# A change to a kernel

A Trainium2 kernel in raw Bass. Each change is traced through the code before it is run; then its result is given, and at the end why.

## The inputs

The reference program's inputs, by name, type and shape:

~~~text
x: float32 [32, 32, 256]
cond_2048: float32 [32, 256]
L0_cond_W_ih: float32 [256, 768]
L0_cond_W_hh: float32 [256, 768]
L0_cond_b_ih: float32 [768]
L0_cond_b_hh: float32 [768]
L0_ffn_w_router: float32 [256, 128]
L0_ffn_w_gate: float32 [256, 1024]
L0_ffn_w_up: float32 [256, 1024]
L0_ffn_w_down: float32 [128, 256]
L0_ffn_amplitudes: float32 [128, 8, 2]
L0_ffn_expert_scale: float32 [128]
L0_ffn_shared_w_gate: float32 [256, 256]
L0_ffn_shared_w_up: float32 [256, 256]
L0_ffn_shared_w_down: float32 [256, 256]
~~~

## The kernel

This version passes the check below. Parts that the changes do not touch are left out, as marked.

~~~python
from contextlib import ExitStack
import concourse.bass as bass
from concourse import mybir
F32 = mybir.dt.float32
F32R = mybir.dt.float32r
BF16 = mybir.dt.bfloat16
ALU = mybir.AluOpType
ACT = mybir.ActivationFunctionType
B, T, D = 32, 32, 256
P = 128
Q = 32
NJ = P // Q
FJ = D // NJ
KB = D // P
TC = P // B
NC = T // TC
E, K, I = 128, 8, 128
TOPK, EPS = 4, 1e-8
UW = 256
NU = K * I // UW + 1
RING = 2
NB = 3
LOWEST, HIGHEST = -3.0e38, 3.0e38
FIRST = 2
HN, R, Z, IN = 0, FJ, 2 * FJ, 3 * FJ
HALF = 3 * FJ
GI = 2 * HALF + FJ
WARM = 30
def build(nc, x, cond, w_ih, w_hh, b_ih, b_hh, w_router, w_gate, w_up, w_down, amplitudes, expert_scale,
          sw_gate, sw_up, sw_down, out):
    with ExitStack() as ctx:
        def sb(name, shape, dt=F32):
            return ctx.enter_context(nc.sbuf_tensor(name, shape, dt))
        def bank(name):
            return ctx.enter_context(nc.psum_tensor(name, [P, 512], F32))
        def sem(name):
            return ctx.enter_context(nc.semaphore(name))
# ... lines 38 to 88 left out
        p1 = sb("p1", [P, 2, UW])
# ... lines 90 to 102 left out
        emT = sb("emT", [P, P])
        coef = sb("coef", [P, 2, K])
        qc = sb("qc", [P, K * I])
        half = sb("half", [P, 4 * I])
        quarter = sb("quarter", [P, 2 * I])
        mixed = sb("mixed", [P, I])
        dhi = sb("dhi", [P, 2, 3, P], F32R)
        dlo = sb("dlo", [P, 2, 3, P], F32R)
        ot = sb("ot", [P, 2, D])
        gates = [bank("gates0"), bank("gates1")]
        unit_bank = [bank(f"unit{n}") for n in range(NB)]
        route = bank("route")
        turned = bank("turned")
        down = bank("down")
        gi_bank = [turned, down]
        LOGITS, EMT, COEF = slice(0, 2 * E), slice(2 * E, 3 * E), slice(3 * E, 3 * E + K)
        last_turned, last_down = gates[1], gates[0]
        ld_bias = sem("ld_bias")
        ld_wih = [sem(f"ld_wih{s}") for s in range(KB)]
        ld_whh = [sem(f"ld_whh{s}") for s in range(KB)]
        ld_h0 = sem("ld_h0")
        ld_x0 = sem("ld_x0")
        ld_x1 = sem("ld_x1")
        ld_x2 = sem("ld_x2")
        ld_xtok = sem("ld_xtok")
        ld_mix = sem("ld_mix")
        ld_routed = [sem(f"ld_routed{s}") for s in range(KB)]
        ld_shared = [sem(f"ld_shared{s}") for s in range(KB)]
        ld_router = sem("ld_router")
        ld_down = sem("ld_down")
# ... lines 133 to 166 left out
        logits_ready = sem("logits_ready")
        unit_ready = sem("unit_ready")
        th_ready = sem("th_ready")
        p1_ready = sem("p1_ready")
        q_ready = sem("q_ready")
        topk_step = sem("topk_step")
        ex_ready = sem("ex_ready")
        emT_turned = sem("emT_turned")
        emT_ready = sem("emT_ready")
        coef_psum = sem("coef_psum")
        coef_ready = sem("coef_ready")
        pool_mix = sem("pool_mix")
        turned_ready = sem("turned_ready")
        dhi_ready = sem("dhi_ready")
        dlo_ready = sem("dlo_ready")
        down_ready = sem("down_ready")
        out_ready = sem("out_ready")
        stored = [sem("stored0"), sem("stored1")]
        TOPK_STEPS = 7
        PIECES = [(0, 0), (1, 0), (0, 1), (1, 1), (2, 0), (2, 1), (3, 0), (3, 1), (4, 0), (4, 1)]
        EARLY = 5
        LAST = NC - 1
        block = ctx.enter_context(nc.Block())
        def rows(w, s):
            return w.rearrange("(j s c) n -> s j c n", j=NJ, s=KB)[s]
        def gi_slot(n, a):
            early = {(FIRST, 0): (0, 1), (FIRST, 1): (0, 2), (FIRST + 1, 0): (0, 3), (FIRST + 1, 1): (1, 3)}
            return early.get((n, a), (n - 2, a))
        def gi_index(n, a):
            return 2 * (n - FIRST) + a
        def gi_due(c, k):
            return [(n, a) for n in range(FIRST, NC) for a in range(2) if gi_slot(n, a) == (c, k)]
        def x_due(c, k):
            early = {FIRST: (0, 0), FIRST + 1: (0, 2)}
            return [n for n in range(FIRST, NC) if early.get(n, (n - 3, 1)) == (c, k)]
        def after(c, k):
            return (c, k - 1) if k else (c - 1, TC - 1)
        def unit_order(p):
            return list(range(NU)) if p < NC - 1 else [NU - 1] + list(range(NU - 1))
        def load_x(queue, t0, t1, loaded):
            for j in range(NJ):
                queue.dma_start(xj[Q * j:Q * (j + 1), t0:t1, :], x[:, t0:t1, FJ * j:FJ * (j + 1)]).then_inc(loaded, 16)
        @block.sync
        def _(sp):
            sp.dma_start(wih[:, 0, :], rows(w_ih, 0)).then_inc(ld_wih[0], 16)
            load_x(sp, 0, TC, ld_x0)
            sp.dma_start(wih[:, 1, :], rows(w_ih, 1)).then_inc(ld_wih[1], 16)
            for s in range(KB):
                sp.dma_start(whh[:, s, 0:D], rows(w_hh, s)[:, :, 2 * D:3 * D]).then_inc(ld_whh[s], 16)
                sp.dma_start(whh[:, s, D:3 * D], rows(w_hh, s)[:, :, 0:2 * D]).then_inc(ld_whh[s], 16)
            load_x(sp, TC, 4 * TC, ld_x1)
            for s in range(KB):
                sp.dma_start(rraw[:, s, :], rows(w_router, s)).then_inc(ld_router, 16)
            for g, up, loaded, c0, c1 in ((w_gate, w_up, ld_routed, 0, K * I),
                                          (sw_gate, sw_up, ld_shared, K * I, K * I + 2 * I)):
                for s in range(KB):
                    sp.dma_start(wraw[:, s, 0, c0:c1], rows(g, s)).then_inc(loaded[s], 16)
                    sp.dma_start(wraw[:, s, 1, c0:c1], rows(up, s)).then_inc(loaded[s], 16)
            sp.dma_start(amp[:, :, :], amplitudes).then_inc(ld_mix, 16)
            sp.dma_start(scale_e[:, :], expert_scale.rearrange("(e o) -> e o", o=1)).then_inc(ld_mix, 16)
            load_x(sp, 4 * TC, T, ld_x2)
            sp.dma_start(draw[:, 0, :], w_down).then_inc(ld_down, 16)
            sp.dma_start(draw[:, 1:3, :], sw_down.rearrange("(s p) n -> p s n", p=P)).then_inc(ld_down, 16)
            for t in range(TC):
                sp.dma_start(xtok[Q * t:Q * (t + 1), :, :],
                             x.rearrange("b (c t) d -> t b c d", t=TC)[t]).then_inc(ld_xtok, 16)
            def relayout(n):
                sp.wait_ge(gi_lo, gi_index(n, 1) + 1)
                if n == FIRST:
                    sp.wait_ge(bias_tok_ready, 6)
                if n >= FIRST + RING:
                    sp.wait_ge(pre_ready, TC * (n - RING + 1))
                for j in range(NJ):
                    sp.dma_start(gi[Q * j:Q * (j + 1), n % RING].bitcast(F32), gi_halves[:, n % 2, j].bitcast(F32))\
                        .then_inc(gi_loaded[n % RING], 16)
            def store(p):
                sp.wait_ge(out_ready, p + 1)
                sp.dma_start(out.rearrange("b (c t) d -> c t b d", t=TC)[p], ot[:, p % 2, :]).then_inc(stored[p % 2], 16)
            relayout(FIRST)
            relayout(FIRST + 1)
            for p in range(NC):
                if FIRST + 2 + p < NC:
                    relayout(FIRST + 2 + p)
                store(p)
            for parity in range(2):
                sp.wait_ge(stored[parity], 16 * (NC // 2))
        @block.gpsimd
        def _(pool):
# ... lines 255 to 269 left out
            def halves(t):
                c, k = t // TC, t % TC
                pool.wait_ge(hT_ready, t + 2)
                if k == 0 and c >= 2:
                    pool.wait_ge(unit_ready, NU * (c - 1))
                pool.tensor_copy(hThi[:, c % 2, :, k, :], hT[:, c % 2, :, k, :]).then_inc(hThi_ready, 1)
                pool.wait_ge(hThi_ready, t + 1)
                pool.tensor_tensor(hTlo[:, c % 2, :, k, :], hT[:, c % 2, :, k, :],
                                   hThi[:, c % 2, :, k, :].bitcast(F32), ALU.subtract).then_inc(hTlo_ready, 1)
            def mix_basis(p):
                pool.wait_ge(coef_ready, p + 1)
                pool.wait_ge(q_ready, NU * p + NU - 1)
                pool.tensor_tensor(qc[:, :].rearrange("p (k i) -> p k i", k=K),
                                   q[:, p % 2, :].rearrange("p (k i) -> p k i", k=K),
                                   coef[:, p % 2, :].rearrange("p (k o) -> p k o", o=1).to_broadcast([P, K, I]),
                                   ALU.mult).then_inc(pool_mix, 1)
                pool.wait_ge(pool_mix, 4 * p + 1)
                pool.tensor_tensor(half[:, :], qc[:, 0:4 * I], qc[:, 4 * I:8 * I], ALU.add).then_inc(pool_mix, 1)
                pool.wait_ge(pool_mix, 4 * p + 2)
                pool.tensor_tensor(quarter[:, :], half[:, 0:2 * I], half[:, 2 * I:4 * I], ALU.add)\
                    .then_inc(pool_mix, 1)
                pool.wait_ge(pool_mix, 4 * p + 3)
                if p >= 1:
                    pool.wait_ge(turned_ready, p)
                pool.tensor_tensor(mixed[:, :], quarter[:, 0:I], quarter[:, I:2 * I], ALU.add)\
                    .then_inc(pool_mix, 1)
            def lo_piece(i):
                u, s = PIECES[i]
                cols = slice(UW * u, UW * (u + 1))
                pool.wait_ge(w_hi, i + 2)
                pool.tensor_tensor(wlo[:, s, :, cols], wraw[:, s, :, cols], whi[:, s, :, cols].bitcast(F32),
                                   ALU.subtract).then_inc(w_lo_late, 1)
            def lo_down():
                pool.wait_ge(w_hi, len(PIECES) + 2)
                pool.tensor_tensor(dlo_w[:, :, :], draw[:, :, :], dhi_w[:, :, :].bitcast(F32), ALU.subtract)\
                    .then_inc(w_lo_late, 1)
            def lo_x(n):
                pool.wait_ge(xhi_ready, n - FIRST + 1)
                pool.tensor_tensor(x_lo[:, n % 2].rearrange("p s b t -> p t s b"),
                                   xT[:, TC * n:TC * (n + 1), :].rearrange("p t (s b) -> p t s b", s=KB),
                                   x_hi[:, n % 2].bitcast(F32).rearrange("p s b t -> p t s b"),
                                   ALU.subtract).then_inc(xlo_ready, 1)
            def lo_gi(n, a):
                pool.wait_ge(gi_hi, gi_index(n, a) + 1)
                part = gi_halves[:, n % 2, 2 * a:2 * a + 2]
                pool.tensor_tensor(part[:, :, HALF + R:HALF + IN], part[:, :, HALF + R:HALF + IN].bitcast(F32),
                                   part[:, :, R:IN].bitcast(F32), ALU.subtract).then_inc(gi_lo, 1)
            def lo_bias():
                for n in range(2):
                    pool.wait_ge(bias_tok_ready, 4)
                    pool.tensor_tensor(gi_halves[:, n, :, HALF:HALF + FJ], bias_tok[:, :, HN:HN + FJ],
                                       gi_halves[:, n, :, HN:HN + FJ].bitcast(F32), ALU.subtract)\
                        .then_inc(bias_tok_ready, 1)
            pool.wait_ge(wih_split, 1)
            pool.tensor_tensor(wih_lo[:, 1, :], wih[:, 1, :], wih_hi[:, 1, :].bitcast(F32), ALU.subtract)\
                .then_inc(wih_split, 1)
            for c in range(NC):
                for k in range(TC):
                    halves(TC * c + k)
# ... lines 329 to 335 left out
                        lo_piece(5)
                    if (c, k) == (1, 0):
                        for i in range(6, 9):
                            lo_piece(i)
                    if (c, k) == (1, 1):
                        lo_piece(9)
                    if (c, k) == (1, 2):
                        lo_down()
                    if k == 0 and c >= 2:
                        mix_basis(c - 2)
            mix_basis(LAST - 1)
            scaled = q[:, LAST % 2, :]
            pool.wait_ge(q_ready, NU * LAST + 3)
            pool.tensor_tensor(half[:, 0:2 * I], scaled[:, 0:2 * I], scaled[:, 2 * I:4 * I], ALU.add)\
                .then_inc(tail_mix, 1)
            pool.wait_ge(tail_mix, 1)
            pool.wait_ge(q_ready, NU * LAST + 4)
            pool.tensor_tensor(quarter[:, :], half[:, 0:2 * I], scaled[:, 4 * I:6 * I], ALU.add).then_inc(tail_mix, 1)
        @block.scalar
        def _(act):
            act.wait_ge(const_ready, 8)
            act.activation(ident_r[:, :], ident[:, :], ACT.Copy).then_inc(ident_ready, 1)
            for s in range(KB):
                act.wait_ge(ld_wih[s], 16)
            act.activation(wih_hi[:, :, :], wih[:, :, :], ACT.Copy).then_inc(wih_split, 1)
            def hi_x(n):
                act.wait_ge(x_turned, n)
                if n >= FIRST + 2:
                    act.wait_ge(gi_psum, gi_index(n - 2, 1) + 1)
                act.activation(x_hi[:, n % 2].rearrange("p s b t -> p t s b"),
                               xT[:, TC * n:TC * (n + 1), :].rearrange("p t (s b) -> p t s b", s=KB),
                               ACT.Copy).then_inc(xhi_ready, 1)
            def hi_gi(n, a):
                act.wait_ge(gi_biased, gi_index(n, a) + 1)
                part = gi_halves[:, n % 2, 2 * a:2 * a + 2]
                act.activation(part[:, :, R:IN], part[:, :, HALF + R:HALF + IN].bitcast(F32), ACT.Copy)\
                    .then_inc(gi_hi, 1)
            def copy_bias_tok():
                act.wait_ge(bias_tok_psum, 1)
                for a in range(2):
                    act.activation(bias_tok[:, 2 * a:2 * a + 2, :], gi_bank[a][:, :].rearrange("p (j n) -> p j n", j=2),
                                   ACT.Copy).then_inc(bias_tok_ready, 1)
                act.wait_ge(bias_tok_ready, 2)
                for n in range(2):
                    act.activation(gi_halves[:, n, :, HN:HN + FJ], bias_tok[:, :, HN:HN + FJ], ACT.Copy)\
                        .then_inc(bias_tok_ready, 1)
            def tanh_rz(t):
                act.wait_ge(gates_ready, t + 1)
                act.activation(trz[:, :], gates[t % 2][:, R:R + 2 * FJ], ACT.Tanh, scale=0.5).then_inc(rz_ready, 1)
                act.wait_ge(rz_ready, t + 1)
                act.activation(sc_mul[:, :, 1], trz[:, FJ:2 * FJ], ACT.Copy, bias=0.5, scale=-0.5)\
                    .then_inc(omz_ready, 1)
            def tanh_n(t):
                act.wait_ge(pre_ready, t + 1)
                act.activation(sc_add[:, :, 0], pre[:, :], ACT.Tanh).then_inc(n_ready, 1)
            def hi_router():
                act.wait_ge(ld_router, 16 * KB)
                act.activation(wrouter[:, :, 0, :], rraw[:, :, :], ACT.Copy).then_inc(w_hi, 1)
            def hi_pieces(first, end):
                for u, s in PIECES[first:end]:
                    cols = slice(UW * u, UW * (u + 1))
                    act.wait_ge(ld_routed[s] if u < NU - 1 else ld_shared[s], 16 * 2)
                    act.activation(whi[:, s, :, cols], wraw[:, s, :, cols], ACT.Copy).then_inc(w_hi, 1)
            def hi_down():
                act.wait_ge(ld_down, 32)
                act.activation(dhi_w[:, :, :], draw[:, :, :], ACT.Copy).then_inc(w_hi, 1)
            def tanh_gate(n):
                act.wait_ge(unit_ready, n + 1)
                if n >= 2:
                    act.wait_ge(p1_ready, n - 1)
                act.activation(th[:, n % 2, :], unit_bank[n % NB][:, 0:UW], ACT.Tanh, scale=0.5)\
                    .then_inc(th_ready, 1)
            def softmax_exp(p):
                act.wait_ge(topk_step, TOPK_STEPS * p + 3)
                act.activation(ex[:, :], lx[:, 0:E], ACT.Exp, bias=negmax[:, :], accum_out=exsum[:, :])\
                    .then_inc(ex_ready, 1)
            def copy_emT(p):
                act.wait_ge(emT_turned, p + 1)
                act.activation(emT[:, :], route[:, EMT], ACT.Copy).then_inc(emT_ready, 1)
            def hi_turned(p, source, parts, step):
                act.wait_ge(turned_ready, step)
                if p >= 2:
                    act.wait_ge(down_ready, p - 1)
                act.activation(dhi[:, p % 2, parts, :], source[:, 0:3 * P].rearrange("p (a b) -> p a b", a=3)[:, parts],
                               ACT.Copy).then_inc(dhi_ready, 1)
            def slot(c, k):
                p = c - 1
                def input_shares():
                    for n, a in gi_due(*after(c, k)):
                        hi_gi(n, a)
                    for n in x_due(c, k):
                        hi_x(n)
                if c == 0:
                    if k == 0:
                        copy_bias_tok()
                    if k == 1:
                        hi_router()
                        hi_pieces(0, 2)
                    if k == 2:
                        hi_pieces(2, 4)
                    if k == 3:
                        hi_pieces(4, 6)
                    input_shares()
                    if k == 3:
                        hi_pieces(6, 8)
                elif k == 0:
                    if p >= 1:
                        tanh_gate(NU * p - 1)
                    else:
                        hi_pieces(8, 10)
                    input_shares()
                    softmax_exp(p)
                elif k == 1:
                    tanh_gate(NU * p)
                    if p == 0:
                        hi_down()
                    input_shares()
                elif k == 2:
                    tanh_gate(NU * p + 1)
                    copy_emT(p)
                    if p >= 1:
                        hi_turned(p - 1, turned, slice(0, 3), p)
                    input_shares()
                elif k == 3:
                    tanh_gate(NU * p + 2)
                    tanh_gate(NU * p + 3)
            for c in range(NC):
                for k in range(TC):
                    t = TC * c + k
                    tanh_rz(t)
                    tanh_n(t)
                    slot(c, k)
            tanh_gate(NU * LAST - 1)
            softmax_exp(LAST)
            tanh_gate(NU * LAST)
            copy_emT(LAST)
            tanh_gate(NU * LAST + 1)
            tanh_gate(NU * LAST + 2)
            hi_turned(LAST, last_turned, slice(1, 3), LAST)
            tanh_gate(NU * LAST + 3)
            hi_turned(LAST - 1, turned, slice(0, 3), LAST + 1)
            tanh_gate(NU * LAST + 4)
            hi_turned(LAST, last_turned, slice(0, 1), LAST + 2)
        @block.tensor
        def _(pe):
            def x_part(t):
                g = gates[t % 2]
                if t == TC:
                    pe.wait_ge(x_turned, 2)
                for j in range(NJ):
                    which, bias = (pick4[:, j, :], bsum[:, 0, :]) if t == 0 else \
                        (pick[0:2 * Q + NJ, j, :], bias3[0:2 * Q + NJ, :])
                    pe.matmul(g[Q * j:Q * (j + 1), 0:4 * FJ], which, bias,
                              start=True, stop=False, skip_group_check=True)
# ... lines 490 to 496 left out
            def gi_part(n, a):
# ... lines 498 to 507 left out
                if c >= 3:
                    pe.wait_ge(out_ready if a else dlo_ready, c - 2)
                for s in range(KB):
                    for m, (st, w) in enumerate(((x_hi, wih_hi), (x_hi, wih_lo), (x_lo, wih_hi))):
                        last = pe.matmul(dst[:, :].rearrange("p (j n) -> p j n", j=2)[:, :, R:4 * FJ],
                                         st[:, n % 2, s, :, :].rearrange("p b t -> p (b t)"),
                                         w[:, s, :].rearrange("p (g j c) -> p j g c", g=3, j=NJ)[:, 2 * a:2 * a + 2],
                                         start=(s == 0 and m == 0), stop=(s == KB - 1 and m == 2))
                last.then_inc(gi_psum, 1)
            def bias_for_tokens():
                pe.wait_ge(bias_step, 11)
                for j in range(NJ):
                    last = pe.matmul(gi_bank[j // 2][:, 4 * FJ * (j % 2):4 * FJ * (j % 2 + 1)],
                                     pick_tok[0:2 * Q + NJ, j, :], bias3[0:2 * Q + NJ, :], start=True, stop=True)
                last.then_inc(bias_tok_psum, 1)
            def inject(t):
                n = t // TC
                if t % TC == 0:
                    pe.wait_ge(gi_loaded[n % RING], 16 * NJ * ((n - FIRST) // RING + 1))
                for a in range(2):
                    pe.matmul(gates[t % 2][:, 0:HALF], ident_r[:, :], gi[:, n % RING, t % TC, HALF * a:HALF * (a + 1)],
                              start=(a == 0), stop=False, skip_group_check=True)
            def h_part(t):
                pe.wait_ge(hT_ready, t + 1)
                g = gates[t % 2]
                for s in range(KB):
                    if t == 0:
                        pe.wait_ge(ld_whh[s], 32)
                    for j in range(NJ):
                        st = hT0[:, B * s:B * (s + 1)] if t == 0 else hT[:, (t - 1) // TC % 2, s, (t - 1) % TC, :]
                        last = pe.matmul(g[Q * j:Q * (j + 1), HN:HN + 3 * FJ], st,
                                         whh[:, s, :].rearrange("p (g j c) -> p j g c", g=3, j=NJ)[:, j],
                                         start=False, stop=(s == KB - 1), skip_group_check=True)
                last.then_inc(gates_ready, 1)
            def three(dst, p, cols, blocks):
                for s in blocks:
                    for n, (st, w) in enumerate(((hThi, whi), (hThi, wlo), (hTlo, whi))):
                        last = pe.matmul(dst, st[:, p % 2, s, :, :].rearrange("p t b -> p (t b)"), w[:, s, :, cols],
                                         start=(s == 0 and n == 0), stop=(s == KB - 1 and n == 2))
                return last
            def logits(p):
# ... lines 549 to 551 left out
                else:
                    pe.wait_ge(coef_ready, p)
                for s in range(KB):
                    pe.matmul(route[:, LOGITS], hThi[:, p % 2, s, :, :].rearrange("p t b -> p (t b)"),
                              wrouter[:, s, :, :].rearrange("p a e -> p (a e)"),
                              start=(s == 0), stop=False, skip_group_check=True)
                for s in range(KB):
                    last = pe.matmul(route[:, 0:E], hTlo[:, p % 2, s, :, :].rearrange("p t b -> p (t b)"),
                                     wrouter[:, s, 0, :], start=False, stop=(s == KB - 1), skip_group_check=True)
                last.then_inc(logits_ready, 1)
            def unit(n, blocks):
                p = n // NU
                u = unit_order(p)[n % NU]
                if p == 0:
                    for s in blocks:
                        i = PIECES.index((u, s))
                        if i < EARLY:
                            pe.wait_ge(w_lo, i + 2)
                        else:
                            pe.wait_ge(w_lo_late, i - EARLY + 1)
                if n >= NB and 0 in blocks:
                    pe.wait_ge(q_ready, n - NB + 1)
                last = three(unit_bank[n % NB][:, :].rearrange("p (g n) -> p g n", g=2), p, slice(UW * u, UW * (u + 1)), blocks)
                if KB - 1 in blocks:
                    last.then_inc(unit_ready, 1)
            def turn_em(p):
                pe.wait_ge(topk_step, TOPK_STEPS * p + 5)
                pe.transpose(route[:, EMT], em[:, :], ident[:, :]).then_inc(emT_turned, 1)
            def coefficients(p):
                if p == 0:
                    pe.wait_ge(mix_step, 6)
                pe.wait_ge(emT_ready, p + 1)
                pe.matmul(route[:, COEF], emT[:, :], mix[:, :], start=True, stop=True).then_inc(coef_psum, 1)
            def turn_hidden(p):
                pe.wait_ge(q_ready, NU * (p + 1))
                pe.wait_ge(pool_mix, 4 * (p + 1))
                n = p + 4
                if n < NC:
                    pe.wait_ge(gi_biased, gi_index(n, 0) + 1)
                if p >= 1:
                    pe.wait_ge(dlo_ready, p)
                pe.transpose(turned[:, 0:P], mixed[:, :], ident[:, :])
                pe.transpose(turned[:, P:2 * P], shared[:, p % 2, 0:P], ident[:, :])
                pe.transpose(turned[:, 2 * P:3 * P], shared[:, p % 2, P:2 * P], ident[:, :]).then_inc(turned_ready, 1)
            def project(p):
                n = p + 4
                if n < NC:
                    pe.wait_ge(gi_biased, gi_index(n, 1) + 1)
                if p == 0:
                    pe.wait_ge(w_lo_late, len(PIECES) - EARLY + 1)
                pe.wait_ge(dlo_ready, p + (1 if p < LAST - 1 else 2))
                if p >= 1:
                    pe.wait_ge(out_ready, p)
                for a in range(3):
                    for n, (st, w) in enumerate(((dhi, dhi_w), (dhi, dlo_w), (dlo, dhi_w))):
                        last = pe.matmul(down[:, 0:D], st[:, p % 2, a, :], w[:, a, :],
                                         start=(a == 0 and n == 0), stop=(a == 2 and n == 2))
                last.then_inc(down_ready, 1)
            def last_shared_turned():
                pe.wait_ge(q_ready, NU * LAST + 1)
                for a in range(1, 3):
                    last = pe.transpose(last_turned[:, P * a:P * (a + 1)], shared[:, LAST % 2, P * (a - 1):P * a],
                                        ident[:, :])
                last.then_inc(turned_ready, 1)
            def last_shared_projected():
                pe.wait_ge(dlo_ready, LAST)
                for a in range(1, 3):
                    for n, (st, w) in enumerate(((dhi, dhi_w), (dhi, dlo_w), (dlo, dhi_w))):
                        pe.matmul(last_down[:, 0:D], st[:, LAST % 2, a, :], w[:, a, :],
                                  start=(a == 1 and n == 0), stop=False, skip_group_check=True)
            def last_mixed():
                pe.wait_ge(tail_mix, 2)
                for n, part in enumerate((quarter[:, 0:I], quarter[:, I:2 * I], q[:, LAST % 2, 6 * I:7 * I],
                                          q[:, LAST % 2, 7 * I:8 * I])):
                    if n == 2:
                        pe.wait_ge(q_ready, NU * NC)
                    last = pe.matmul(last_turned[:, 0:P], part, ident[:, :], start=(n == 0), stop=(n == 3))
                last.then_inc(turned_ready, 1)
                pe.wait_ge(dhi_ready, LAST + 2)
                for n, (st, w) in enumerate(((dhi, dhi_w), (dhi, dlo_w), (dlo, dhi_w))):
                    if n == 2:
                        pe.wait_ge(dlo_ready, LAST + 2)
                    last = pe.matmul(last_down[:, 0:D], st[:, LAST % 2, 0, :], w[:, 0, :],
                                     start=False, stop=(n == 2), skip_group_check=True)
                last.then_inc(down_ready, 1)
            def filler(c, k):
                p = c - 1
                if p >= 0:
                    if k == 0:
                        logits(p)
                        unit(NU * p, range(KB))
                    if k == 1:
                        unit(NU * p + 1, range(KB))
                        unit(NU * p + 2, [0])
                    if k == 2:
# ... lines 647 to 650 left out
                        unit(NU * p + 3, range(KB))
                        coefficients(p)
                    if k == 3:
                        if p >= 1:
# ... lines 655 to 668 left out
            pe.wait_ge(bias_step, 11)
            for c in range(NC):
                for k in range(TC):
                    t = TC * c + k
                    h_part(t)
                    if t + 1 < TC * FIRST:
                        x_part(t + 1)
                    elif t + 1 < T:
                        inject(t + 1)
                    filler(c, k)
            n = NU * LAST
            logits(LAST)
            unit(n, range(KB))
            unit(n + 1, [0])
            turn_em(LAST)
            unit(n + 1, [1])
            unit(n + 2, [0])
            coefficients(LAST)
            last_shared_turned()
            unit(n + 2, [1])
            unit(n + 3, range(KB))
            last_shared_projected()
            turn_hidden(LAST - 1)
            unit(n + 4, range(KB))
            project(LAST - 1)
            last_mixed()
        @block.vector
        def _(dve):
            dve.memset(empty[:, :], 0.0).then_inc(empty_ready, 1)
            for zeros in (pick4, pick, pick_tok):
                dve.memset(zeros[:, :, :], 0.0).then_inc(zeroed, 1)
            dve.memset(ident[:, :], 0.0).then_inc(zeroed, 1)
            dve.memset(bias3[:, :], 0.0).then_inc(zeroed, 1)
            dve.memset(sc_mul[:, :, :], 0.0).then_inc(zeroed, 1)
            dve.memset(lx[:, E:E + TOPK], LOWEST).then_inc(zeroed, 1)
            dve.memset(keys[:, TOPK:8], LOWEST).then_inc(zeroed, 1)
            dve.wait_ge(ld_bias, 32)
            dve.tensor_copy(bsum[:, 0, HN:HN + FJ], bh4[:, 2, :]).then_inc(bias_step, 1)
# ... lines 707 to 715 left out
            dve.transpose(hT0[:, :], h0[:, :]).then_inc(hT_ready, 1)
            dve.tensor_scalar(hhalf[:, :], h0[:, :], 0.5, None, ALU.mult).then_inc(hhalf_ready, 1)
            for a in range(3):
                dve.tensor_copy(bpart[:, a, :], bsum[:, a, :]).then_inc(bias_step, 1)
# ... lines 720 to 728 left out
            def gru_step(t):
                c, k = t // TC, t % TC
                g = gates[t % 2]
                dve.wait_ge(rz_ready, t + 1)
                dve.scalar_tensor_tensor(out=m[:, :], in0=trz[:, 0:FJ], scalar=1.0, in1=g[:, HN:HN + FJ],
                                         op0=ALU.add, op1=ALU.mult).then_inc(m_ready, 1)
                dve.wait_ge(m_ready, t + 1)
                share = g[:, IN:IN + FJ] if c < FIRST else gi[:, c % RING, k, 2 * HALF:GI].bitcast(F32)
                dve.scalar_tensor_tensor(out=pre[:, :], in0=m[:, :], scalar=0.5, in1=share,
                                         op0=ALU.mult, op1=ALU.add).then_inc(pre_ready, 1)
                dve.wait_ge(hhalf_ready, t + 1)
                dve.scalar_tensor_tensor(out=sc_add[:, :, 1], in0=trz[:, FJ:2 * FJ], scalar=1.0, in1=hhalf[:, :],
                                         op0=ALU.add, op1=ALU.mult).then_inc(blend_ready, 1)
                dve.wait_ge(blend_ready, t + 1)
                dve.wait_ge(n_ready, t + 1)
                dve.tensor_tensor_scan(sc_out[:, :, :].rearrange("p f a -> p (f a)"),
                                       sc_mul[:, :, :].rearrange("p f a -> p (f a)"),
                                       sc_add[:, :, :].rearrange("p f a -> p (f a)"),
                                       0.0, ALU.mult, ALU.add).then_inc(h_ready, 1)
                dve.wait_ge(h_ready, t + 1)
                if k == 0 and c >= 2:
                    dve.wait_ge(hTlo_ready, TC * (c - 1))
                dve.transpose(hT[:, c % 2, :, k, :], sc_out[:, :, 1]).then_inc(hT_ready, 1)
                dve.tensor_scalar(hhalf[:, :], sc_out[:, :, 1], 0.5, None, ALU.mult).then_inc(hhalf_ready, 1)
            def turn_x(t0, t1, loaded):
                dve.wait_ge(loaded, 16 * NJ)
                dve.transpose(xT[:, t0:t1, :].rearrange("p t f -> p (t f)"),
                              xj[:, t0:t1, :].rearrange("p t f -> p (t f)")).then_inc(x_turned, 1)
            def lo_router():
                dve.wait_ge(w_hi, 1)
                dve.tensor_tensor(wrouter[:, :, 1, :], rraw[:, :, :],
                                  wrouter[:, :, 0, :].bitcast(F32), ALU.subtract).then_inc(w_lo, 1)
            def lo_piece(i):
                u, s = PIECES[i]
                cols = slice(UW * u, UW * (u + 1))
                dve.wait_ge(w_hi, i + 2)
                dve.tensor_tensor(wlo[:, s, :, cols], wraw[:, s, :, cols], whi[:, s, :, cols].bitcast(F32),
                                  ALU.subtract).then_inc(w_lo, 1)
            def mixing_table(step):
                if step == 0:
# ... lines 769 to 771 left out
                if step == 0:
                    dve.tensor_tensor(amp2[:, :, :], amp[:, :, :], amp[:, :, :], ALU.mult).then_inc(mix_step, 1)
                elif step == 1:
                    dve.tensor_tensor(pk[:, :], amp2[:, :, 0], amp2[:, :, 1], ALU.add).then_inc(mix_step, 1)
# ... lines 776 to 779 left out
                elif step == 4:
                    dve.reciprocal(prec[:, :], prec[:, :]).then_inc(mix_step, 1)
                else:
                    dve.tensor_scalar(mix[:, :], pk[:, :], prec[:, :], scale_e[:, :], ALU.mult, ALU.mult)\
                        .then_inc(mix_step, 1)
            def gated_p1(n):
                dve.wait_ge(th_ready, n + 1)
                if n >= 2:
                    dve.wait_ge(q_ready, n - 1)
                dve.scalar_tensor_tensor(out=p1[:, n % 2, :], in0=th[:, n % 2, :], scalar=1.0,
                                         in1=unit_bank[n % NB][:, 0:UW], op0=ALU.add, op1=ALU.mult)\
                    .then_inc(p1_ready, 1)
            def gated_q(n):
                p = n // NU
                u = unit_order(p)[n % NU]
                dve.wait_ge(p1_ready, n + 1)
                if n % NU == 0 and p >= 2:
                    dve.wait_ge(pool_mix, 4 * (p - 2) + 1)
                dst = q[:, p % 2, UW * u:UW * (u + 1)] if u < NU - 1 else shared[:, p % 2, :]
                dve.scalar_tensor_tensor(out=dst, in0=p1[:, n % 2, :], scalar=0.5, in1=unit_bank[n % NB][:, UW:2 * UW],
                                         op0=ALU.mult, op1=ALU.mult).then_inc(q_ready, 1)
            def scaled_q(u):
                n = NU * LAST + 1 + u
                if u == 0:
                    dve.wait_ge(coef_ready, NC)
                    dve.wait_ge(pool_mix, 4 * (LAST - 2) + 1)
                dve.wait_ge(p1_ready, n + 1)
                for k in (2 * u, 2 * u + 1):
                    a, b = (I * (k % 2), I * (k % 2 + 1))
                    last = dve.scalar_tensor_tensor(out=q[:, LAST % 2, I * k:I * (k + 1)], in0=p1[:, n % 2, a:b],
                                                    scalar=coef[:, LAST % 2, k:k + 1],
                                                    in1=unit_bank[n % NB][:, UW + a:UW + b],
                                                    op0=ALU.mult, op1=ALU.mult)
                last.then_inc(q_ready, 1)
            def bias_gi(n, a):
                i = gi_index(n, a)
                dve.wait_ge(gi_psum, i + 1)
                if n >= FIRST + 2 and a == 0:
                    dve.wait_ge(gi_loaded[n % RING], 16 * NJ * ((n - FIRST) // RING))
                dve.tensor_tensor(gi_halves[:, n % 2, 2 * a:2 * a + 2, HALF + R:GI].bitcast(F32),
                                  gi_bank[a][:, :].rearrange("p (j n) -> p j n", j=2)[:, :, R:4 * FJ],
                                  bias_tok[:, 2 * a:2 * a + 2, R:4 * FJ], ALU.add).then_inc(gi_biased, 1)
            def copy_logits(p):
                dve.wait_ge(logits_ready, p + 1)
                dve.tensor_reduce(lx[:, 0:E], route[:, LOGITS].rearrange("p (a e) -> p e a", a=2), mybir.AxisListType.X,
                                  ALU.add).then_inc(lx_ready, 1)
            def topk_max(p):
                dve.wait_ge(lx_ready, p + 1)
                dve.max(v8[:, :], lx[:, 0:E]).then_inc(topk_step, 1)
            def topk_keys(p):
                dve.wait_ge(topk_step, TOPK_STEPS * p + 1)
                dve.tensor_scalar(negmax[:, :], v8[:, 0:1], -1.0, None, ALU.mult).then_inc(topk_step, 1)
                dve.tensor_copy(keys[:, 0:TOPK], v8[:, 0:TOPK]).then_inc(topk_step, 1)
            def topk_mark(p):
                dve.wait_ge(topk_step, TOPK_STEPS * p + 3)
                dve.match_replace(out=marked[:, :], in_to_replace=keys[:, :], in_values=lx[:, :],
                                  imm_value=HIGHEST).then_inc(topk_step, 1)
            def topk_em(p):
                dve.wait_ge(topk_step, TOPK_STEPS * p + 4)
                dve.wait_ge(ex_ready, p + 1)
                dve.scalar_tensor_tensor(out=em[:, :], in0=marked[:, 0:E], scalar=HIGHEST, in1=ex[:, :],
                                         op0=ALU.is_equal, op1=ALU.mult, accum_out=sum4[:, :]).then_inc(topk_step, 1)
            def topk_den(p):
                dve.wait_ge(topk_step, TOPK_STEPS * p + 5)
                dve.scalar_tensor_tensor(out=den[:, :], in0=exsum[:, :], scalar=EPS, in1=sum4[:, :],
                                         op0=ALU.mult, op1=ALU.add).then_inc(topk_step, 1)
            def topk_rec(p):
                dve.wait_ge(topk_step, TOPK_STEPS * p + 6)
                dve.reciprocal(rec[:, :], den[:, :]).then_inc(topk_step, 1)
            def scale_coefficients(p):
                dve.wait_ge(topk_step, TOPK_STEPS * (p + 1))
                dve.wait_ge(coef_psum, p + 1)
                dve.tensor_scalar(coef[:, p % 2, :], route[:, COEF], rec[:, :], 0.5 if p == LAST else 1.0,
                                  ALU.mult, ALU.mult).then_inc(coef_ready, 1)
            def lo_turned(p, source, parts, step):
                dve.wait_ge(dhi_ready, step)
                dve.tensor_tensor(dlo[:, p % 2, parts, :], source[:, 0:3 * P].rearrange("p (a b) -> p a b", a=3)[:, parts],
                                  dhi[:, p % 2, parts, :].bitcast(F32), ALU.subtract).then_inc(dlo_ready, 1)
            def residual(p, source):
                dve.wait_ge(down_ready, p + 1)
                if p == 0:
                    dve.wait_ge(ld_xtok, 16 * TC)
                if p >= 2:
                    dve.wait_ge(stored[p % 2], 16 * (p // 2))
                dve.tensor_tensor(ot[:, p % 2, :], source[:, 0:D], xtok[:, p, :], ALU.add).then_inc(out_ready, 1)
            def slot(c, k):
                p = c - 1
                for n, a in gi_due(*after(c, k)):
                    bias_gi(n, a)
                for n in x_due(c, k):
                    if n >= FIRST + 2:
                        turn_x(TC * n, TC * (n + 1), ld_x2)
                if c == 0:
                    if k == 0:
                        turn_x(TC, 3 * TC, ld_x1)
                    if k == 1:
                        turn_x(3 * TC, 4 * TC, ld_x1)
                        lo_router()
                        lo_piece(0)
                    if k == 2:
                        lo_piece(1)
                        lo_piece(2)
                    if k == 3:
                        lo_piece(3)
                        lo_piece(4)
                elif k == 0:
                    copy_logits(p)
                    if p == 0:
                        mixing_table(0)
                    topk_max(p)
                    if p == 0:
                        mixing_table(1)
                        mixing_table(2)
                    else:
                        gated_p1(NU * p - 1)
                    topk_keys(p)
                    if p == 0:
                        mixing_table(3)
                        mixing_table(4)
                    else:
                        gated_q(NU * p - 1)
                    topk_mark(p)
                    if p == 0:
                        mixing_table(5)
                elif k == 1:
                    topk_em(p)
                    gated_p1(NU * p)
                    topk_den(p)
                    gated_q(NU * p)
                    topk_rec(p)
                elif k == 2:
                    gated_p1(NU * p + 1)
                    if p >= 1:
                        lo_turned(p - 1, turned, slice(0, 3), p)
                    gated_q(NU * p + 1)
                    scale_coefficients(p)
                elif k == 3:
                    gated_p1(NU * p + 2)
                    gated_p1(NU * p + 3)
                    gated_q(NU * p + 2)
                    gated_q(NU * p + 3)
                    if p >= 1:
                        residual(p - 1, down)
            for c in range(NC):
                for k in range(TC):
                    gru_step(TC * c + k)
                    slot(c, k)
            n = NU * LAST
            gated_p1(n - 1)
            copy_logits(LAST)
            gated_q(n - 1)
            topk_max(LAST)
            topk_keys(LAST)
            topk_mark(LAST)
            topk_em(LAST)
            topk_den(LAST)
            topk_rec(LAST)
            gated_p1(n)
            gated_q(n)
            scale_coefficients(LAST)
            for u in range(NU - 1):
                gated_p1(n + 1 + u)
                scaled_q(u)
                if u == 1:
                    lo_turned(LAST, last_turned, slice(1, 3), LAST)
                if u == 2:
                    lo_turned(LAST - 1, turned, slice(0, 3), LAST + 1)
            residual(LAST - 1, down)
            lo_turned(LAST, last_turned, slice(0, 1), LAST + 2)
            residual(LAST, last_down)
_INS = ['x', 'cond_2048', 'L0_cond_W_ih', 'L0_cond_W_hh', 'L0_cond_b_ih', 'L0_cond_b_hh', 'L0_ffn_w_router',
        'L0_ffn_w_gate', 'L0_ffn_w_up', 'L0_ffn_w_down', 'L0_ffn_amplitudes', 'L0_ffn_expert_scale',
        'L0_ffn_shared_w_gate', 'L0_ffn_shared_w_up', 'L0_ffn_shared_w_down']
_OUT = ((B, T, D), 'float32')
def kernel(**inputs):
    import numpy as _np
    import concourse.bacc as _bacc
    from concourse import mybir as _mybir
    from concourse.bass_utils import run_bass_kernel_spmd as _run
    nc = _bacc.Bacc("TRN2", target_bir_lowering=False, num_devices=1)
    arrays, args = {}, []
    for name in _INS:
        a = _np.ascontiguousarray(inputs[name])
        arrays[f"in_{name}_dram"] = a
        args.append(nc.dram_tensor(f"in_{name}_dram", a.shape, _mybir.dt.from_np(a.dtype), kind="ExternalInput").ap())
    shape, dtype = _OUT
    out = nc.dram_tensor("out_0_dram", shape, _mybir.dt.from_np(_np.dtype(dtype)), kind="ExternalOutput").ap()
# ... lines 967 to 970 left out
~~~

## The check

Each version is built for the chip and then run in the instruction-level simulator with its race detector on. The run must end, and the outputs must be finite and agree with the reference within bounds. A version can fail by a data race, a semaphore race, a deadlock, NaN or inf, wrong values, a read of memory that it has not written, or a refusal by the build. The simulator fills memory that was never written with NaN and refuses most reads of bytes that still belong to an earlier tile.

## Change 1, to the kernel above

~~~diff
--- before.py
+++ after.py
@@ -117,6 +117,8 @@
         gi_bank = [turned, down]
         LOGITS, EMT, COEF = slice(0, 2 * E), slice(2 * E, 3 * E), slice(3 * E, 3 * E + K)
         last_turned, last_down = gates[1], gates[0]
+        turned_copy = qc[:, 0:3 * P]
+        scaled_up = qc[:, 3 * P:3 * P + 2 * UW].rearrange("p (n c) -> p n c", n=2)
         ld_bias = sem("ld_bias")
         ld_wih = [sem(f"ld_wih{s}") for s in range(KB)]
         ld_whh = [sem(f"ld_whh{s}") for s in range(KB)]
@@ -177,6 +179,8 @@
         coef_ready = sem("coef_ready")
         pool_mix = sem("pool_mix")
         turned_ready = sem("turned_ready")
+        turned_copied = sem("turned_copied")
+        up_scaled = sem("up_scaled")
         dhi_ready = sem("dhi_ready")
         dlo_ready = sem("dlo_ready")
         down_ready = sem("down_ready")
@@ -345,6 +349,10 @@
                         mix_basis(c - 2)
             mix_basis(LAST - 1)
             scaled = q[:, LAST % 2, :]
+            pool.wait_ge(turned_copied, 1)
+            pool.wait_ge(dhi_ready, LAST + 1)
+            pool.tensor_tensor(dlo[:, (LAST - 1) % 2], turned_copy.rearrange("p (a b) -> p a b", a=3),
+                               dhi[:, (LAST - 1) % 2].bitcast(F32), ALU.subtract).then_inc(dlo_ready, 1)
             pool.wait_ge(q_ready, NU * LAST + 3)
             pool.tensor_tensor(half[:, 0:2 * I], scaled[:, 0:2 * I], scaled[:, 2 * I:4 * I], ALU.add)\
                 .then_inc(tail_mix, 1)
@@ -412,6 +420,19 @@
             def copy_emT(p):
                 act.wait_ge(emT_turned, p + 1)
                 act.activation(emT[:, :], route[:, EMT], ACT.Copy).then_inc(emT_ready, 1)
+            def scale_up(u):
+                n = NU * LAST + 1 + u
+                act.wait_ge(unit_ready, n + 1)
+                if u == 0:
+                    act.wait_ge(coef_ready, NC)
+                    act.wait_ge(pool_mix, 4 * (LAST - 1) + 2)
+                if u >= 2:
+                    act.wait_ge(q_ready, n - 1)
+                for k in range(2):
+                    last = act.activation(scaled_up[:, u % 2, I * k:I * (k + 1)],
+                                          unit_bank[n % NB][:, UW + I * k:UW + I * (k + 1)], ACT.Copy,
+                                          scale=coef[:, LAST % 2, 2 * u + k:2 * u + k + 1])
+                last.then_inc(up_scaled, 1)
             def hi_turned(p, source, parts, step):
                 act.wait_ge(turned_ready, step)
                 if p >= 2:
@@ -469,12 +490,14 @@
             softmax_exp(LAST)
             tanh_gate(NU * LAST)
             copy_emT(LAST)
-            tanh_gate(NU * LAST + 1)
-            tanh_gate(NU * LAST + 2)
-            hi_turned(LAST, last_turned, slice(1, 3), LAST)
-            tanh_gate(NU * LAST + 3)
-            hi_turned(LAST - 1, turned, slice(0, 3), LAST + 1)
-            tanh_gate(NU * LAST + 4)
+            for u in range(NU - 1):
+                scale_up(u)
+                tanh_gate(NU * LAST + 1 + u)
+                if u == 0:
+                    hi_turned(LAST, last_turned, slice(1, 3), LAST)
+                if u == 2:
+                    hi_turned(LAST - 1, turned, slice(0, 3), LAST + 1)
+                    act.activation(turned_copy, turned[:, 0:3 * P], ACT.Copy).then_inc(turned_copied, 1)
             hi_turned(LAST, last_turned, slice(0, 1), LAST + 2)
         @block.tensor
         def _(pe):
@@ -619,7 +642,7 @@
                     for n, (st, w) in enumerate(((dhi, dhi_w), (dhi, dlo_w), (dlo, dhi_w))):
                         pe.matmul(last_down[:, 0:D], st[:, LAST % 2, a, :], w[:, a, :],
                                   start=(a == 1 and n == 0), stop=False, skip_group_check=True)
-            def last_mixed():
+            def last_mixed_turned():
                 pe.wait_ge(tail_mix, 2)
                 for n, part in enumerate((quarter[:, 0:I], quarter[:, I:2 * I], q[:, LAST % 2, 6 * I:7 * I],
                                           q[:, LAST % 2, 7 * I:8 * I])):
@@ -627,6 +650,7 @@
                         pe.wait_ge(q_ready, NU * NC)
                     last = pe.matmul(last_turned[:, 0:P], part, ident[:, :], start=(n == 0), stop=(n == 3))
                 last.then_inc(turned_ready, 1)
+            def last_mixed_projected():
                 pe.wait_ge(dhi_ready, LAST + 2)
                 for n, (st, w) in enumerate(((dhi, dhi_w), (dhi, dlo_w), (dlo, dhi_w))):
                     if n == 2:
@@ -682,16 +706,17 @@
             unit(n + 1, [0])
             turn_em(LAST)
             unit(n + 1, [1])
+            coefficients(LAST)
             unit(n + 2, [0])
-            coefficients(LAST)
             last_shared_turned()
             unit(n + 2, [1])
             unit(n + 3, range(KB))
-            last_shared_projected()
             turn_hidden(LAST - 1)
             unit(n + 4, range(KB))
+            last_shared_projected()
+            last_mixed_turned()
             project(LAST - 1)
-            last_mixed()
+            last_mixed_projected()
         @block.vector
         def _(dve):
             dve.memset(empty[:, :], 0.0).then_inc(empty_ready, 1)
@@ -800,17 +825,10 @@
                                          op0=ALU.mult, op1=ALU.mult).then_inc(q_ready, 1)
             def scaled_q(u):
                 n = NU * LAST + 1 + u
-                if u == 0:
-                    dve.wait_ge(coef_ready, NC)
-                    dve.wait_ge(pool_mix, 4 * (LAST - 2) + 1)
                 dve.wait_ge(p1_ready, n + 1)
-                for k in (2 * u, 2 * u + 1):
-                    a, b = (I * (k % 2), I * (k % 2 + 1))
-                    last = dve.scalar_tensor_tensor(out=q[:, LAST % 2, I * k:I * (k + 1)], in0=p1[:, n % 2, a:b],
-                                                    scalar=coef[:, LAST % 2, k:k + 1],
-                                                    in1=unit_bank[n % NB][:, UW + a:UW + b],
-                                                    op0=ALU.mult, op1=ALU.mult)
-                last.then_inc(q_ready, 1)
+                dve.wait_ge(up_scaled, u + 1)
+                dve.tensor_tensor(q[:, LAST % 2, UW * u:UW * (u + 1)], p1[:, n % 2, :], scaled_up[:, u % 2, :],
+                                  ALU.mult).then_inc(q_ready, 1)
             def bias_gi(n, a):
                 i = gi_index(n, a)
                 dve.wait_ge(gi_psum, i + 1)
@@ -918,32 +936,31 @@
                     gated_p1(NU * p + 3)
                     gated_q(NU * p + 2)
                     gated_q(NU * p + 3)
-                    if p >= 1:
+                    if 1 <= p < LAST - 1:
                         residual(p - 1, down)
             for c in range(NC):
                 for k in range(TC):
                     gru_step(TC * c + k)
                     slot(c, k)
             n = NU * LAST
+            copy_logits(LAST)
             gated_p1(n - 1)
-            copy_logits(LAST)
+            topk_max(LAST)
             gated_q(n - 1)
-            topk_max(LAST)
             topk_keys(LAST)
+            residual(LAST - 2, down)
             topk_mark(LAST)
             topk_em(LAST)
             topk_den(LAST)
+            gated_p1(n)
             topk_rec(LAST)
-            gated_p1(n)
             gated_q(n)
             scale_coefficients(LAST)
             for u in range(NU - 1):
                 gated_p1(n + 1 + u)
                 scaled_q(u)
-                if u == 1:
+                if u == 0:
                     lo_turned(LAST, last_turned, slice(1, 3), LAST)
-                if u == 2:
-                    lo_turned(LAST - 1, turned, slice(0, 3), LAST + 1)
             residual(LAST - 1, down)
             lo_turned(LAST, last_turned, slice(0, 1), LAST + 2)
             residual(LAST, last_down)
~~~

### Trace

1. The hunks, in order.
- Two views of `qc`: `turned_copy` (columns 0 to 383) and `scaled_up` (columns 384 to 895, two slots of 256).
- New semaphores `turned_copied` and `up_scaled`.
- Pool tail: a subtract writes `dlo[:, (LAST - 1) % 2]` and increments `dlo_ready`.
- ACT: new `scale_up(u)` reads `unit_bank` and `coef`, writes `scaled_up`, increments `up_scaled`.
- ACT tail: a loop over u; `hi_turned(LAST, ..., slice(1, 3))` moves to u == 0, `hi_turned(LAST - 1)` stays after the third unit, followed by a copy of `turned`.
- PE: `last_mixed` is split in two; `coefficients(LAST)` moves earlier; `last_shared_projected`, `last_mixed_turned` and `project(LAST - 1)` are reordered.
- DVE `scaled_q`: one `tensor_tensor` from SBUF; two waits removed.
- DVE loop: `residual` runs only for 1 <= p < 6; `residual(LAST - 2, down)` goes to the tail; tail lines are swapped; `lo_turned(LAST - 1)` is removed and `lo_turned(LAST, slice(1, 3))` moves to u == 0.

2. Constants: NC = 8, LAST = 7, NU = 5, NB = 3, n = NU * LAST = 35. The tail units are 36 to 39, in banks 0, 1, 2, 0. `qc` has 1024 columns and the views end at 384 + 512 = 896, so they fit and do not overlap.

3. Does ACT overwrite `qc` while Pool still reads it? `scale_up(0)` waits `pool_mix` >= 4*6 + 2 = 26. In `mix_basis(6)` the second increment comes from the `half` add, the last reader of `qc`. `turned_copy` is written later on the same ACT queue, which is strict FIFO. Closed by `act.wait_ge(pool_mix, 4 * (LAST - 1) + 2)`.

4. `scaled_up` has two slots. Slot 0 is rewritten by `scale_up(2)`, n = 38, behind `q_ready` >= 37. `gated_q(35)` makes 36 and `scaled_q(0)` makes 37, so its reader has finished. `scale_up(3)` waits 38, which is `scaled_q(1)`. The waits removed from `scaled_q` were `coef_ready` 8 and `pool_mix` 21; both now stand in `scale_up(0)` (8 and 26), reached through `up_scaled`.

5. Can ACT and DVE read one unit bank together? The Trainium skill's PSUM page counts read against read as a collision. In ACT order `scale_up(u)` precedes `tanh_gate(36 + u)`, and `gated_p1(36 + u)` waits for that `th_ready`. `scaled_q` no longer reads PSUM. `scale_up(1)` uses bank 1 while DVE is on bank 0. PE `unit(39)` rewrites bank 0 after `q_ready` >= 37, which follows every reader of unit 36.

6. Deadlock? `coefficients(LAST)` needs `emT_ready` 8; ACT gives it after `tanh_gate(35)`, whose unit is already issued. `scale_up(0)` needs `coef_ready` 8, and DVE reaches `scale_coefficients(LAST)` after `gated_q(35)`, with no need of unit 36's tanh. `unit(37)` needs `q_ready` 35. `last_shared_turned` needs 36, from `gated_q(35)`. `turn_hidden(6)` needs `q_ready` 35, `pool_mix` 28 and `dlo_ready` 6; Pool's `mix_basis(6)` precedes its new waits. ACT at u == 2 then gets `turned_ready` 8. Pool gets `turned_copied`, does its subtract, and goes on to `tail_mix`. PE passes `last_mixed_turned`, then `project(6)`, so `residual(6)` completes before `lo_turned(LAST, slice(0, 1))`. No cycle appears.

7. The moved `residual(5)`: it waits `down_ready` 6, from `project(5)`; the filler that issues it is partly left out. `project(6)` waits `out_ready` 6, which this residual supplies before the final loop. `project(5)` waits `out_ready` 5, given by `residual(4)` at c = 6, p = 5 < 6. It closes on the printed lines.

8. Now `dlo_ready`. In the loop, `lo_turned(p - 1)` for p = 1 to 6 gives six increments, all from DVE. Two more follow before the last one: DVE's `lo_turned(LAST, last_turned, slice(1, 3), LAST)` and Pool's new subtract for LAST - 1. Before the change both were on DVE in a fixed order, so value 7 always meant the shared part of LAST. Is that order still fixed?

9. Pool's side: it waits `turned_copied` >= 1 and `dhi_ready` >= 8. `dhi_ready` counts six from the loop, 7 from `hi_turned(LAST, slice(1, 3))`, 8 from `hi_turned(LAST - 1)`. DVE's side waits only `dhi_ready` 7. So Pool's increment is ordered after ACT's seventh, but that says nothing of DVE's subtract having finished. ACT must be checked for an indirect wait on it.

10. ACT between the two copies: `scale_up(1)` waits `unit_ready` 38. `tanh_gate(37)` waits `p1_ready` 36. `scale_up(2)` waits `q_ready` 37, met by `scaled_q(0)`. `tanh_gate(38)` waits `p1_ready` 37, met by `gated_p1(36)`. `hi_turned(6)` waits `turned_ready` 8 and `down_ready` 5. The DVE order is `gated_p1(36)`, `scaled_q(0)`, `lo_turned(LAST)`, `gated_p1(37)`. Every value ACT needs is published before `lo_turned(LAST)`; an ACT wait on `p1_ready` 38 or `q_ready` 38 would be later, and none lies on this path.

11. PE's contribution to that path: `turned_ready` 8 comes from `turn_hidden(6)`, behind `unit(38)` with `q_ready` 36, and `dlo_ready` 6. None of these is later than `lo_turned(LAST)` either. Pool's earlier `mix_basis(6)` depends on `coef_ready` 7 and `q_ready` 34. Hence Pool's subtract and DVE's `lo_turned(LAST, slice(1, 3))` are unordered, and so are their increments.

12. Who waits in between? `last_shared_projected` has `pe.wait_ge(dlo_ready, LAST)`, value 7, with six guaranteed. It follows `unit(39)`, whose `q_ready` 37 is again `scaled_q(0)`, before `lo_turned(LAST)`. So 7 can be met by DVE's increment or by Pool's. If Pool's arrives first, PE reads `dlo[:, 1, 1:3]` while DVE may still be writing it. `project(6)` waits 8 and needs both increments, and `last_mixed_projected` waits 9, so those two are sound. The passing code keeps `w_lo` and `w_lo_late` as separate semaphores for the two engines doing the weight subtracts; here one semaphore is shared.

13. Remaining places. Pool reads `turned_copy` and `dhi` in SBUF only, so the PSUM ban on GpSimd is respected. `dlo[:, 0]` is rewritten after `down_ready` 5, passed through ACT, which covers `project(4)`. `last_mixed_turned` writes `gates[1]` after `tail_mix` 2, which needs `q_ready` 39; that follows `lo_turned(LAST)` on DVE's queue, and PE has already waited `dlo_ready` in `last_shared_projected`. That last protection weakens with the same ambiguous wait. The `[P, 1]` scale on a Copy is a pointer operand that ACTIVATE accepts.

14. Weighing: space, `qc` reuse, unit banks and progress all close. The open fault is `dlo_ready` value 7, which two unordered increments from Pool and DVE can meet, with a PE wait resting on it. It lies in the ordering structure, whatever the times of one run, so a detector that follows waits and increments should report it. Typical timing favours DVE first, so wrong numbers are unlikely; the data race on `dlo` is a consequence of the same wait. The forecast is a semaphore race.

Verdict before the run: it fails with a semaphore race (chance of passing: 12 in 100).

### Result

The version failed with a semaphore race.

~~~text
SemaphoreRace: Pool (I-434) increments semaphore 168:dlo_ready from 7 to 8 and is not ordered after PE (I-1970)'s wait for it >= 7, which can be met by DVE (I-2861) (incremented it to 7) and also by this update: on hardware the wait may pass after either.
~~~

## Trying a fix

Step 12 found it. The wait for 7 is `last_shared_projected`'s; DVE's 6 to 7 is `lo_turned(LAST, last_turned, slice(1, 3), LAST)`, Pool's 7 to 8 the new subtract. Pool's increment needs its own semaphore, awaited by `project(LAST - 1)`; DVE's final count becomes 8.

~~~diff
--- before.py
+++ after.py
@@ -184,4 +184,5 @@
         dhi_ready = sem("dhi_ready")
         dlo_ready = sem("dlo_ready")
+        dlo_pool = sem("dlo_pool")
         down_ready = sem("down_ready")
         out_ready = sem("out_ready")
@@ -353,5 +354,5 @@
             pool.wait_ge(dhi_ready, LAST + 1)
             pool.tensor_tensor(dlo[:, (LAST - 1) % 2], turned_copy.rearrange("p (a b) -> p a b", a=3),
-                               dhi[:, (LAST - 1) % 2].bitcast(F32), ALU.subtract).then_inc(dlo_ready, 1)
+                               dhi[:, (LAST - 1) % 2].bitcast(F32), ALU.subtract).then_inc(dlo_pool, 1)
             pool.wait_ge(q_ready, NU * LAST + 3)
             pool.tensor_tensor(half[:, 0:2 * I], scaled[:, 0:2 * I], scaled[:, 2 * I:4 * I], ALU.add)\
@@ -623,5 +624,8 @@
                 if p == 0:
                     pe.wait_ge(w_lo_late, len(PIECES) - EARLY + 1)
-                pe.wait_ge(dlo_ready, p + (1 if p < LAST - 1 else 2))
+                if p < LAST - 1:
+                    pe.wait_ge(dlo_ready, p + 1)
+                else:
+                    pe.wait_ge(dlo_pool, 1)
                 if p >= 1:
                     pe.wait_ge(out_ready, p)
@@ -655,5 +659,5 @@
                 for n, (st, w) in enumerate(((dhi, dhi_w), (dhi, dlo_w), (dlo, dhi_w))):
                     if n == 2:
-                        pe.wait_ge(dlo_ready, LAST + 2)
+                        pe.wait_ge(dlo_ready, LAST + 1)
                     last = pe.matmul(last_down[:, 0:D], st[:, LAST % 2, 0, :], w[:, 0, :],
                                      start=False, stop=(n == 2), skip_group_check=True)
~~~

Only DVE now raises `dlo_ready`: 6 in the loop, 7 for the shared part and 8 for the mixed part, matching PE's waits. `project(6)` reads `dlo[:, 0]`, which `dlo_pool` guards. A stale count would deadlock, but the printed waits agree. The added semaphore fits if allocation near 168 has room. A second fault in the reordered tail, where some filler lines are left out, remains the main risk. Chance of passing: 87 in 100.

The patched version passed the check.

The run confirms that the counts and the new `dlo_pool` fit together and that the reordered tail ends with correct outputs; the patched version was not run on a chip. The patch cures the fault: each PE wait for `dlo_ready` or `dlo_pool` now counts one engine's increments, and the subtract stays on Pool. It gives up no overlap and costs one semaphore. In the printed tail, `dhi_ready`, `q_ready` and `tail_mix` each have one engine raising them, so none needs the same mend.

## Why change 1 failed

An increment that a wait does not count must be ordered after that wait, or after the increments that the wait counts. Pool's increment is ordered neither after PE's wait for 7 nor after DVE's increment to 7, so it can meet the wait in DVE's place. A run on the chip could give wrong values: the skill's overview calls engines independent processors, joined only by semaphores, so PE could read `dlo[:, 1, 1:3]` before DVE's subtract is complete. In the original kernel both increments came from DVE's one queue, in a fixed order.

The trace in hindsight. The verdict was right. Steps 8 to 12 decided it.

Step 7 rested partly on the left-out filler. The message, being the first failure, does not test what steps 3 to 7 and 13 close, but the patched version, which keeps the lines of steps 3 to 5 and 7, passed.

To carry over. When a change moves one of several increments of a counting semaphore to another engine, list every wait on an intermediate value and check that each increment it does not count is ordered after that wait, or after the increments that it counts.
